# A change to a kernel

A Trainium2 kernel in raw Bass. Each change is traced through the code before it is run; then its result is given, and at the end why.

## The inputs

The reference program's inputs, by name, type and shape:

~~~text
x: float32 [16, 128, 256]
ctx_2048: float32 [16, 128, 256]
mask_BxS2_bk0: bool [16, 128]
L0_ffn_router_w: float32 [256, 16]
L0_ffn_router_b: float32 [16]
L0_ffn_expert_w: float32 [256, 256]
L0_ffn_expert_b: float32 [256]
L1_ffn_w_r: float32 [256]
L1_ffn_b_r: float32 []
L1_ffn_w1: float32 [256, 1024]
L1_ffn_b1: float32 [1024]
L1_ffn_w2: float32 [1024, 256]
L1_ffn_b2: float32 [256]
~~~

## The kernel

This version passes the check below. Parts that the changes do not touch are left out, as marked.

~~~python
from contextlib import ExitStack
import concourse.bass as bass
from concourse import mybir
F32 = mybir.dt.float32
BF16 = mybir.dt.bfloat16
I32 = mybir.dt.int32
U8 = mybir.dt.uint8
ALU = mybir.AluOpType
ACT = mybir.ActivationFunctionType
AX = mybir.AxisListType
P = 128
NB = 16
D = 256
NH = 8
C = P // NH
Q = 32
NU = NB // 2
STEPS = 2 * NH
NE = 16
KE = NB * P // NE
KT = P // 2
DF = 4 * D
NF = DF // P
NG = 4
EPS = 1e-5
MASKED = -1e30
SLOTS = 3
QROWS = 6 * C
SROWS = QROWS + 2
DIGITS = 15
DIGITS_A_TURN = 5
def build_program(nc, x, ctx_2048, mask, router_w, router_b, expert_w, expert_b,
                  w_r, b_r, w1, b1, w2, b2, out):
    with ExitStack() as stack:
        def sb(name, shape, dt=F32):
            return stack.enter_context(nc.sbuf_tensor(name, shape, dt))
        def bank(name):
            return stack.enter_context(nc.psum_tensor(name, [P, 512], F32))
        def sem(name):
            return stack.enter_context(nc.semaphore(name))
        q_parts_dram = nc.dram_tensor("q_parts_dram", (NU, 3, C, NH, 2 * D), BF16, kind="Internal").ap()
        k_parts_dram = nc.dram_tensor("k_parts_dram", (NU, 3, C, NH, 2 * D), BF16, kind="Internal").ap()
        xs = sb("xs", [P, NB, D])
        ctx = sb("ctx", [P, NB, D])
        ctx_stage = sb("ctx_stage", [P, 2, D])
        x_stage = sb("x_stage", [P, 2, D])
# ... lines 47 to 54 left out
        mv0 = sb("mv0", [P, 2, 2])
        st = sb("st", [P, 2, 6])
        var16 = sb("var16", [P, 2])
        rstd_q = sb("rstd_q", [P, 2])
        minus_half = sb("minus_half", [P, 2])
        qn = sb("qn", [P, 2, D])
        q_rest = sb("q_rest", [P, 2 * D])
        q_parts = sb("q_parts", [P, 3, 2 * D], BF16)
        k_rest = sb("k_rest", [P, 2 * D])
        k_parts = sb("k_parts", [P, 3, 2 * D], BF16)
# ... lines 65 to 67 left out
        high = sb("high", [P, 1])
# ... lines 69 to 80 left out
        eb_rows = sb("eb_rows", [P, D + NE])
        logits = sb("logits", [P, NB, NE])
        lg_max = sb("lg_max", [P, NB])
        lg_sum = sb("lg_sum", [P, NB])
        lg_inv = sb("lg_inv", [P, NB])
        st_probs = sb("st_probs", [P, 2, P])
        ident = sb("ident", [P, P])
        ident_bf = sb("ident_bf", [P, P], BF16)
        earlier = sb("earlier", [P, P])
        same_expert = sb("same_expert", [P, P], BF16)
        earlier_batch = sb("earlier_batch", [P, P], BF16)
        batch_of = sb("batch_of", [P, NH])
        free_i = sb("free_i", [P, P], I32)
# ... lines 94 to 105 left out
        junk = sb("junk", [P, 2, P])
        trial = sb("trial", [P, 2, 3], I32)
        thr = sb("thr", [P, 1], I32)
        cand = sb("cand", [P, 3], I32)
        taken = sb("taken", [P, 1], I32)
        count = sb("count", [P, 3], BF16)
        reached = sb("reached", [P, 3])
        digit = sb("digit", [P, 1])
        above = sb("above", [P, 2, P])
        equal = sb("equal", [P, 2, P])
        running = sb("running", [P, 2, P])
        totals = sb("totals", [P, 2], BF16)
        base = sb("base", [P, 2])
        need = sb("need", [P, 1])
        gated = sb("gated", [P, 2, P])
        gate = sb("gate", [P, NB])
        mask_u8 = sb("mask_u8", [P, NB, P], U8)
# ... lines 123 to 160 left out
        t1_bank = bank("t1_bank")
# ... lines 162 to 174 left out
        neg_loaded = [sem("s_neg_loaded0"), sem("s_neg_loaded1")]
        block = stack.enter_context(nc.Block())
        def is_first(u):
            return isinstance(u, int) and u == 0
        def is_n(u, n):
            return isinstance(u, int) and u == n
        def wait_apart(eng, semaphore, value):
            eng.wait_ge(semaphore, value)
            eng.sem_inc(s["passed"], 1)
        @block.sync
        def _(sp):
            x_rows = x.rearrange("b c n -> c b n")
            ctx_rows = ctx_2048.rearrange("b c n -> c b n")
            def load_stage(u):
                if not is_first(u):
                    sp.wait_ge(s["ctx_t"], u)
                    sp.wait_ge(s["k_split"], u)
                    sp.wait_ge(s["q_split"], u)
                sp.dma_start(ctx_stage[:, :, :], ctx_rows[:, bass.ds(2 * u, 2), :]).then_inc(s["staged"], 16)
                sp.dma_start(x_stage[:, :, :], x_rows[:, bass.ds(2 * u, 2), :]).then_inc(s["staged"], 16)
            def write_k_parts(u):
                sp.wait_ge(s["k_split"], u + 1)
                for part in range(3):
                    sp.dma_start(k_parts_dram[u, part].rearrange("d h n -> h d n"),
                                 k_parts[:, part, :]).then_inc(s["parts_written"], 16)
            def write_q_parts(u):
                sp.wait_ge(s["q_split"], u + 1)
                for part in range(3):
                    sp.dma_start(q_parts_dram[u, part].rearrange("d h n -> h d n"),
                                 q_parts[:, part, :]).then_inc(s["parts_written"], 16)
            def load_stacks(u, reused):
                slot = u % SLOTS
                wait_apart(sp, s["parts_written"], 96 * (u + 1))
                if not is_first(u):
                    wait_apart(sp, s["stacks_loaded"], 96 * u)
                if reused:
                    wait_apart(sp, s["scorest_ready"], STEPS * (u - SLOTS + 1))
                k_rows = k_parts_dram[u].rearrange("p d h n -> (p d) (h n)")
                q_rows = q_parts_dram[u].rearrange("p d h n -> p d (h n)")
                k_to = k_stack[:, slot].rearrange("p h b n -> p (h b n)")
                q_to = q_stack[:, slot].rearrange("p h b n -> p (h b n)")
                n = NH * 2 * D
                sp.dma_start(k_to[0:3 * C], k_rows).then_inc(s["stacks_loaded"], 16)
                sp.dma_start(k_to[3 * C:5 * C], k_rows[0:2 * C]).then_inc(s["stacks_loaded"], 16)
                sp.dma_start(k_to[5 * C:6 * C], k_rows[0:C]).then_inc(s["stacks_loaded"], 16)
                sp.dma_start(q_to[0:3 * C], q_rows[0:1].to_broadcast([3, C, n])).then_inc(s["stacks_loaded"], 16)
                sp.dma_start(q_to[3 * C:5 * C], q_rows[1:2].to_broadcast([2, C, n])).then_inc(s["stacks_loaded"], 16)
                sp.dma_start(q_to[5 * C:6 * C], q_rows[2]).then_inc(s["stacks_loaded"], 16)
            def load_neg_max(u, i):
                wait_apart(sp, s["neg_done"], 2 * u + i + 1)
                for part in range(2):
                    sp.dma_start(q_stack[QROWS + part:QROWS + part + 1, u % SLOTS, :, i, :],
                                 neg_max[:, i, part, :]).then_inc(neg_loaded[i], 16)
            def load_small():
                for half in range(2):
                    sp.dma_start(wr_moving[:, half, 0:D], expert_w[half * P:(half + 1) * P, :]).then_inc(s["w_small"], 16)
                    sp.dma_start(wr_moving[:, half, D:D + NE], router_w[half * P:(half + 1) * P, :]).then_inc(s["w_small"], 16)
                for dst, row in ((eb_rows[:, 0:D], expert_b), (eb_rows[:, D:D + NE], router_b),
                                 (wr_rows[:, :], w_r), (b2_rows[:, :], b2)):
                    sp.dma_start(dst, row.rearrange("(a n) -> a n", a=1).to_broadcast([P, row.shape[0]])).then_inc(s["w_small"], 16)
                sp.dma_start(br_rows[:, :], b_r.to_broadcast([P, 1])).then_inc(s["w_small"], 16)
                with nc.allow_non_contiguous_dma(reason="1024 single biases, one per partition and block"):
                    sp.dma_start(b1s[:, :], b1.rearrange("(k p) -> p k", p=P)).then_inc(s["w_big"], 16)
            load_stage(0)
            sp.dma_start(mask_u8[:, :, :], mask.rearrange("(a b) m -> a b m", a=1).to_broadcast([P, NB, P])).then_inc(s["mask_loaded"], 16)
            sp.wait_ge(s["ones_done"], 1)
            sp.dma_start(k_stack[QROWS:SROWS].rearrange("p s h b n -> p (s h) (b n)"),
                         ones_bf[:, :].unsqueeze(1).to_broadcast([2, SLOTS * NH, 2 * D])).then_inc(s["w_ones"], 16)
            write_k_parts(0)
            write_q_parts(0)
            load_stage(1)
            load_stacks(0, False)
            write_k_parts(1)
            write_q_parts(1)
            load_stage(2)
            load_stacks(1, False)
            sp.dma_start(xs[:, :, :], x_rows).then_inc(s["x_loaded"], 16)
            load_small()
            sp.dma_start(ctx[:, :, :], ctx_rows).then_inc(s["ctx_loaded"], 16)
            def unit(u, more_stage, more_parts, more_max, reused):
                load_neg_max(u, 1)
                if more_parts:
                    write_k_parts(u + 2)
                    write_q_parts(u + 2)
                    if more_stage:
                        load_stage(u + 3)
                    load_stacks(u + 2, reused)
                if more_max:
                    load_neg_max(u + 1, 0)
            unit(0, True, True, True, False)
            unit(1, True, True, True, True)
            with sp.Fori(2, NU - 3) as u:
                unit(u, True, True, True, True)
            unit(NU - 3, False, True, True, True)
            unit(NU - 2, False, False, True, True)
            unit(NU - 1, False, False, False, True)
            sp.wait_ge(s["scorest_ready"], STEPS * NU)
            sp.dma_start(w1s, w1.rearrange("(k p) f -> p k f", p=P)).then_inc(s["w_big"], 16)
            sp.dma_start(w2s, w2.rearrange("(k p) f -> p k f", p=P)).then_inc(s["w_big"], 16)
            def store(t):
                sp.wait_ge(s["f_out"], 2 * t + 2)
                sp.dma_start(out.rearrange("b t n -> t b n")[:, bass.ds(2 * t, 2), :],
                             out_rows[:, bass.ds(2 * t, 2), :]).then_inc(s["out_stored"], 16)
            with sp.Fori(0, NU) as t:
                store(t)
            sp.wait_ge(s["out_stored"], 16 * NU)
        @block.gpsimd
        def _(pool):
# ... lines 283 to 286 left out
            def rest_k(u):
                wait_apart(pool, s["k_high"], u + 1)
                pool.tensor_tensor(k_rest[:, :], ctx_stage[:, :, :].rearrange("p b n -> p (b n)"), k_parts[:, 0, :],
                                   ALU.subtract).then_inc(s["k_rest"], 1)
            def low_k(u):
                wait_apart(pool, s["k_mid"], u + 1)
                pool.tensor_tensor(k_parts[:, 2, :], k_rest[:, :], k_parts[:, 1, :], ALU.subtract).then_inc(s["k_split"], 1)
            def rest_q(u):
                wait_apart(pool, s["q_high"], u + 1)
                pool.tensor_tensor(q_rest[:, :], qn[:, :, :].rearrange("p b n -> p (b n)"), q_parts[:, 0, :],
                                   ALU.subtract).then_inc(s["q_rest"], 1)
            def low_q(u):
                wait_apart(pool, s["q_mid"], u + 1)
                pool.tensor_tensor(q_parts[:, 2, :], q_rest[:, :], q_parts[:, 1, :], ALU.subtract).then_inc(s["q_split"], 1)
            def inverse_root(dst, variance, work, factor, known, summed, ready, n):
                wait_apart(pool, s[known], n + 1)
                pool.tensor_scalar(work, variance, EPS, factor, ALU.add, ALU.mult).then_inc(s[summed], 1)
                wait_apart(pool, s[summed], n + 1)
                pool.tensor_tensor(dst, work, minus_half[:, 0:dst.shape[1]], ALU.pow).then_inc(s[ready], 1)
            def root_q(u):
                inverse_root(rstd_q[:, :], mv0[:, :, 1], var16[:, :], float(C), "stats_q", "var_q", "root_q", u)
            def root_rows(b, i):
                inverse_root(rstd[:, i:i + 1], mv[:, i, 1:2], var_eps[:, i:i + 1], 1.0, "stats1", "var1", "root1", b)
            def keep_rows(rows, b, i):
                pool.tensor_copy(xs[:, b, :], rows[:, i, :]).then_inc(s["kept"], 1)
# ... lines 312 to 324 left out
            def unit(u, first, parts, more_parts, last):
                if parts:
                    low_k(u + 2)
                    rest_q(u + 2)
                fill_values(2 * u + 1, u, 1, first)
                if parts:
                    low_q(u + 2)
                if not first:
                    root_rows(2 * u - 1, 1)
                    keep_rows(x_new, 2 * u - 1, 1)
                if not last:
                    fill_values(2 * u + 2, u + 1, 0, False)
                root_rows(2 * u, 0)
                keep_rows(x_new, 2 * u, 0)
                if more_parts:
                    rest_k(u + 3)
                    root_q(u + 3)
# ... lines 342 to 349 left out
            def c_roots(t):
                for i in range(2):
                    inverse_root(rstd[:, i:i + 1], mv[:, i, 1:2], var_eps[:, i:i + 1], 1.0,
                                 "c_stats", "c_var", "c_root", 2 * t + i)
# ... lines 354 to 374 left out
        def _(dve):
# ... lines 376 to 380 left out
            k = [0]
            def link(ins):
                k[0] += 1
                ins.then_inc(s["consts_done"], 1)
                dve.wait_ge(s["consts_done"], k[0])
            dve.tensor_copy(free_f[:, :], free_i[:, :])
            link(dve.tensor_copy(part_f[:, :], part_i[:, :]))
            dve.tensor_scalar(ident[:, :], free_f[:, :], part_f[:, 0:1], None, ALU.is_equal).then_inc(s["ident_done"], 1)
            dve.wait_ge(s["ident_done"], 1)
            def stats_q(u):
                if not is_first(u):
                    dve.wait_ge(s["q_split"], u)
                dve.wait_ge(s["staged"], 32 * (u + 1))
                for i in range(2):
                    dve.bn_stats(st[:, i, :], x_stage[:, i, :]).then_inc(s["bn_q"], 1)
                wait_apart(dve, s["bn_q"], 2 * u + 2)
                dve.bn_aggr(mv0[:, 0, :], st[:, 0, :])
                dve.bn_aggr(mv0[:, 1, :], st[:, 1, :]).then_inc(s["stats_q"], 1)
            stats_q(0)
            link(dve.tensor_scalar(earlier[:, :], free_f[:, :], part_f[:, 0:1], None, ALU.is_lt))
            dve.tensor_copy(ident_bf[:, :], ident[:, :])
            link(dve.tensor_scalar(work_i[:, :], free_i[:, :], 15, None, ALU.bitwise_and))
            link(dve.tensor_scalar(work_p[:, 0:1], part_i[:, :], 15, None, ALU.bitwise_and))
            link(dve.tensor_scalar(work_p[:, 1:2], part_i[:, :], 4, None, ALU.logical_shift_right))
            dve.tensor_copy(free_lo[:, :], work_i[:, :])
            dve.tensor_copy(part_lo[:, :], work_p[:, 0:1])
# ... lines 407 to 417 left out
            def maximum(step, b, h, i, first_h):
                if first_h:
                    dve.wait_ge(s["max_t"], b - 1)
                dve.wait_ge(s["scores_ready"], step + 1)
                dve.tensor_reduce(row_max[:, i, :, h], score_bank[h % 2][:, :].rearrange("p (m n) -> p m n", m=2),
                                  AX.X, ALU.max).then_inc(s["max_done"], 1)
            def neg_low(b, i):
                dve.wait_ge(s["neg_hi"], b + 1)
                dve.scalar_tensor_tensor(neg_max[:, i, 1, :], t0_bank[0:NH, 0:D], -1.0, neg_max[:, i, 0, :],
                                         ALU.mult, ALU.subtract).then_inc(s["neg_done"], 1)
            def scale_q(u):
                dve.wait_ge(s["root_q"], u + 1)
                for i in range(2):
                    ins = dve.tensor_scalar(qn[:, i, :], x_stage[:, i, :], mv0[:, i, 0:1], rstd_q[:, i:i + 1],
                                            ALU.subtract, ALU.mult)
                ins.then_inc(s["q_ready"], 1)
            def gather_parts(b, i):
                odd_heads = pv_bank[i][:, D:2 * D]
                dve.wait_ge(s["even_taken"], b + 1)
                dve.scalar_tensor_tensor(denom[:, i, :], odd_heads, low[:, 0:1], sum_high[:, i, :],
                                         ALU.mult, ALU.add).then_inc(s["div_step"], 1)
                dve.scalar_tensor_tensor(numer[:, i, :], odd_heads, high[:, 0:1], num_low[:, i, :],
                                         ALU.mult, ALU.add).then_inc(s["div_step"], 1)
            def invert(b, i):
                dve.wait_ge(s["div_step"], 5 * b + 1)
                dve.reciprocal(denom_inv[:, i, :], denom[:, i, :]).then_inc(s["div_step"], 1)
            def bring_over(b, i):
                wait_apart(dve, s["div_step"], 5 * b + 3)
                dve.stream_shuffle(out=denom_own[:, i, :], in_=denom_inv[:, i, :],
                                   mask=[(n + C) % Q for n in range(Q)]).then_inc(s["div_step"], 1)
                dve.wait_ge(s["div_step"], 5 * b + 4)
                dve.tensor_tensor(numer[:, i, :], numer[:, i, :], denom_own[:, i, :], ALU.mult).then_inc(s["div_step"], 1)
            def add_x1(b, i, first):
                dve.wait_ge(s["div_step"], 5 * b + 5)
                if is_n(b, 0):
                    dve.wait_ge(s["x_loaded"], 16)
                if not first:
                    dve.wait_ge(s["kept"], b - 1)
                dve.tensor_tensor(x_new[:, i, :], numer[:, i, :], xs[:, b, :], ALU.add).then_inc(s["x1_done"], 1)
                dve.wait_ge(s["x1_done"], b + 1)
                dve.bn_stats(st3[:, i, :], x_new[:, i, :]).then_inc(s["bn1"], 1)
                wait_apart(dve, s["bn1"], b + 1)
                dve.bn_aggr(mv[:, i, :], st3[:, i, :]).then_inc(s["stats1"], 1)
            def scale_rows(b, i, first):
                if not first:
                    dve.wait_ge(s["xn_t"], b - 1)
                dve.wait_ge(s["root1"], b + 1)
                dve.tensor_scalar(xn[:, i, :], x_new[:, i, :], mv[:, i, 0:1], rstd[:, i:i + 1],
                                  ALU.subtract, ALU.mult).then_inc(s["xn_ready"], 1)
            def take_yw(b):
                dve.wait_ge(s["yw_ready"], b + 1)
                if is_n(b, 0):
                    dve.wait_ge(s["w_small"], 16 * 9)
                dve.tensor_tensor(y[:, b, :], t1_bank[:, 0:D], eb_rows[:, 0:D], ALU.add)
                dve.tensor_tensor(logits[:, b, :], t1_bank[:, D:D + NE], eb_rows[:, D:D + NE], ALU.add).then_inc(s["yw_done"], 1)
            def unit(u, first, second, last, parts, more_parts):
                a, b = 2 * u - 1, 2 * u
                for j in range(STEPS):
                    if not last:
                        maximum(STEPS * (u + 1) + j, 2 * (u + 1) + j // NH, j % NH, j // NH, j % NH == 0)
                    if j == 1:
                        neg_low(2 * u + 1, 1)
                    if j == 1 and not first:
                        gather_parts(a, 1)
                    if j == 1 and parts:
                        scale_q(u + 2)
                    if j == 2 and not first:
                        invert(a, 1)
                    if j == 3 and not first:
                        bring_over(a, 1)
                    if j == 4 and not first:
                        add_x1(a, 1, second)
                    if j == 5 and not first:
                        take_yw(2 * u - 2)
                    if j == 6 and not first:
                        scale_rows(a, 1, second)
                    if j == 9 and not last:
                        neg_low(2 * u + 2, 0)
                    if j == 9:
                        gather_parts(b, 0)
                    if j == 10:
                        invert(b, 0)
                    if j == 11:
                        bring_over(b, 0)
                    if j == 12:
                        add_x1(b, 0, first)
                    if j == 13 and not first:
                        take_yw(a)
                    if j == 14:
                        scale_rows(b, 0, first)
                    if j == 15 and more_parts:
                        stats_q(u + 3)
            def split_first(u):
                high, middle = k_parts[:, 0, :], k_parts[:, 1, :]
                dve.wait_ge(s["k_high"], u + 1)
                dve.tensor_tensor(k_rest[:, :], ctx_stage[:, :, :].rearrange("p b n -> p (b n)"), high,
                                  ALU.subtract).then_inc(s["k_rest"], 1)
                scale_q(u)
                dve.wait_ge(s["k_mid"], u + 1)
                dve.tensor_tensor(k_parts[:, 2, :], k_rest[:, :], middle, ALU.subtract).then_inc(s["k_split"], 1)
                high, middle = q_parts[:, 0, :], q_parts[:, 1, :]
                dve.wait_ge(s["q_high"], u + 1)
                dve.tensor_tensor(q_rest[:, :], qn[:, :, :].rearrange("p b n -> p (b n)"), high,
                                  ALU.subtract).then_inc(s["q_rest"], 1)
                dve.wait_ge(s["q_mid"], u + 1)
                dve.tensor_tensor(q_parts[:, 2, :], q_rest[:, :], middle, ALU.subtract).then_inc(s["q_split"], 1)
            split_first(0)
            dve.wait_ge(s["mask_loaded"], 16)
            dve.tensor_scalar(mask_bias[:, :, :], mask_u8[0:1, :, :], -1.0, -MASKED, ALU.add, ALU.mult)
            dve.tensor_reduce(valid[:, :], mask_u8[:, :, :], AX.X, ALU.max)
            stats_q(1)
            split_first(1)
            for j in range(2):
# ... lines 531 to 549 left out
            unit(NU - 3, False, False, False, True, False)
            unit(NU - 2, False, False, False, False, False)
            unit(NU - 1, False, False, True, False, False)
            gather_parts(NB - 1, 1)
            invert(NB - 1, 1)
            bring_over(NB - 1, 1)
            add_x1(NB - 1, 1, False)
            take_yw(NB - 2)
            scale_rows(NB - 1, 1, False)
            take_yw(NB - 1)
            k[0] = n_consts
            dve.wait_ge(s["yw_done"], NB)
            link(dve.tensor_reduce(lg_max[:, :], logits[:, :, :], AX.X, ALU.max))
            dve.tensor_tensor(logits[:, :, :], logits[:, :, :], lg_max[:, :].unsqueeze(2).to_broadcast([P, NB, NE]),
                              ALU.subtract).then_inc(s["sh_exp"], 1)
            dve.wait_ge(s["sh_exp"], 2)
            link(dve.tensor_reduce(lg_sum[:, :], logits[:, :, :], AX.X, ALU.add))
            link(dve.reciprocal(lg_inv[:, :], lg_sum[:, :]))
            dve.tensor_tensor(logits[:, :, :], logits[:, :, :], lg_inv[:, :].unsqueeze(2).to_broadcast([P, NB, NE]),
                              ALU.mult).then_inc(s["sh_exp"], 1)
            dve.memset(thr[:, :], 0)
            dve.memset(taken[:, :], 0)
            dve.memset(trial[:, 0, :], 4 ** DIGITS)
            for n in range(3):
                dve.memset(cand[:, n:n + 1], (n + 1) * 4 ** (DIGITS - 1))
                ins = dve.memset(trial[:, 1, n:n + 1], (n + 1) * 4 ** (DIGITS - 1))
            ins.then_inc(s["cand_ready"], 1)
            dve.wait_ge(s["st_t"], 1)
            link(dve.tensor_copy(st_probs[:, :, :], t0_bank[:, 0:2 * P].rearrange("p (g t) -> p g t", g=2)))
            marks = junk, above, equal
            with dve.Fori(0, DIGITS // DIGITS_A_TURN) as turn:
                for n in (turn * DIGITS_A_TURN + r for r in range(DIGITS_A_TURN)):
                    dve.wait_ge(s["cand_ready"], 4 * n + 1)
                    for m in range(3):
                        ins = dve.tensor_scalar(marks[m][:, :, :], st_probs[:, :, :], cand[:, m:m + 1].bitcast(F32), None,
                                                ALU.is_ge, ALU.add, accum_out=count[:, m:m + 1])
                    ins.then_inc(s["counted"], 1)
                    dve.tensor_tensor(thr[:, :], thr[:, :], taken[:, :], ALU.bitwise_or)
                    dve.tensor_scalar(trial[:, :, :], trial[:, :, :], 2, None, ALU.logical_shift_right).then_inc(s["cand_ready"], 1)
                    dve.wait_ge(s["cand_ready"], 4 * n + 2)
                    dve.wait_ge(s["totalled"], n + 1)
                    dve.scalar_tensor_tensor(reached[:, :], t1_bank[:, 0:3], float(KE), trial[:, 0, :],
                                             ALU.is_ge, ALU.mult, accum_out=digit[:, :]).then_inc(s["cand_ready"], 1)
                    dve.wait_ge(s["cand_ready"], 4 * n + 3)
                    dve.tensor_copy(taken[:, :], digit[:, :]).then_inc(s["cand_ready"], 1)
                    dve.wait_ge(s["cand_ready"], 4 * n + 4)
                    dve.scalar_tensor_tensor(cand[:, :], trial[:, 1, :], thr[:, 0:1], taken[:, 0:1].to_broadcast([P, 3]),
                                             ALU.bitwise_or, ALU.bitwise_or).then_inc(s["cand_ready"], 1)
            link(dve.tensor_tensor(thr[:, :], thr[:, :], taken[:, :], ALU.bitwise_or))
            threshold = thr[:, :].bitcast(F32)
            dve.tensor_scalar(above[:, :, :], st_probs[:, :, :], threshold, None, ALU.is_gt, ALU.add,
                              accum_out=count[:, 0:1]).then_inc(s["counted"], 1)
            link(dve.tensor_scalar(equal[:, :, :], st_probs[:, :, :], threshold, None, ALU.is_equal))
            for g in range(2):
# ... lines 604 to 613 left out
            link(dve.tensor_tensor(above[:, :, :], above[:, :, :], equal[:, :, :], ALU.add))
            dve.tensor_tensor(gated[:, :, :], above[:, :, :], st_probs[:, :, :], ALU.mult).then_inc(s["gated_ready"], 1)
            dve.wait_ge(s["gate_t"], 1)
            link(dve.tensor_copy(gate[:, :], t0_bank[:, 0:NB]))
# ... lines 618 to 632 left out
            def c_scale(b, i, first):
                if not first:
                    dve.wait_ge(s["c_xn_t"], b - 1)
                dve.wait_ge(s["c_root"], b + 1)
                dve.tensor_scalar(xn[:, i, :], x_new[:, i, :], mv[:, i, 0:1], rstd[:, i:i + 1],
                                  ALU.subtract, ALU.mult).then_inc(s["c_xn"], 1)
            def d_scale(b, i, first):
                if not first:
                    dve.wait_ge(s["d_gath"], b - 1)
                dve.wait_ge(s["d_root"], b + 1)
                dve.tensor_scalar(z[:, i, :], x_new3[:, i, :], mv3[:, i, 0:1], rstd3[:, i:i + 1],
                                  ALU.subtract, ALU.mult).then_inc(s["d_z"], 1)
            def c_max(b, i):
                dve.wait_ge(s["c_scores"], b + 1)
                dve.tensor_reduce(sc_max[:, i:i + 1], c_bank[i][:, 256:384], AX.X, ALU.max).then_inc(s["c_max"], 1)
                dve.wait_ge(s["c_max"], b + 1)
                dve.tensor_scalar(sc_bias[:, i:i + 1], sc_max[:, i:i + 1], -(D ** -0.5), None,
                                  ALU.mult).then_inc(s["c_bias"], 1)
# ... lines 651 to 666 left out
            def d_stats(b, i):
                dve.wait_ge(s["c_x3"], b + 1)
                dve.bn_stats(st3[:, i, :], x_new3[:, i, :]).then_inc(s["d_bn"], 1)
                wait_apart(dve, s["d_bn"], b + 1)
                dve.bn_aggr(mv3[:, i, :], st3[:, i, :]).then_inc(s["d_stats"], 1)
            def d_score(b, i):
                dve.wait_ge(s["d_z"], b + 1)
                dve.tensor_tensor_reduce(out=z_work[:, i, :], in0=z[:, i, :], in1=wr_rows[:, :], scale=1.0, scalar=0.0,
                                         op0=ALU.mult, op1=ALU.add, accum_out=score0[:, i:i + 1]).then_inc(s["d_dot"], 1)
                dve.wait_ge(s["d_dot"], b + 1)
                dve.tensor_tensor(score[:, i:i + 1], score0[:, i:i + 1], br_rows[:, :], ALU.add).then_inc(s["d_score"], 1)
# ... lines 678 to 696 left out
            def f_take(t, first):
                if not first:
                    dve.wait_ge(s["f_sc"], 2 * t)
                dve.wait_ge(s["f_y"], t + 1)
                dve.tensor_tensor(taken_out[:, :], y_bank[:, 0:D], b2_rows[:, :], ALU.add).then_inc(s["f_taken"], 1)
            def f_add(b, i):
                dve.wait_ge(s["kept"], NB + b + 1)
                dve.wait_ge(s["f_sc"], b + 1)
                dve.tensor_tensor(out_rows[:, b, :], put_bank[i][:, 0:D], xs[:, b, :],
                                  ALU.add).then_inc(s["f_out"], 1)
# ... lines 707 to 746 left out
            def exponential(t, j, first):
                act.wait_ge(s["scorest_ready"], t + 1)
                if not first:
                    act.wait_ge(s["pv_done"], t - 3)
                act.activation(probs[:, j % 4, :], scoret_bank[j % 2][:, :], ACT.Exp).then_inc(s["exp_done"], 1)
            def neg_high(b, u, i):
                act.wait_ge(s["max_t"], b + 1)
                if not is_first(u):
                    act.wait_ge(neg_loaded[i], 32 * u)
                act.mul(neg_max[:, i, 0, :], t0_bank[0:NH, 0:D], -1.0).then_inc(s["neg_hi"], 1)
            def take_vt(u):
                act.wait_ge(s["ctx_t"], u + 1)
                act.copy(vt[:, bass.ds(2 * u, 2), :, :].rearrange("p b k c -> p (b k c)"),
                         t0_bank[:, :]).then_inc(s["vt_done"], 1)
            def high_k(u):
                if not is_first(u):
                    act.wait_ge(s["parts_written"], 96 * u)
                act.wait_ge(s["staged"], 32 * (u + 1))
                act.copy(k_parts[:, 0, :], ctx_stage[:, :, :].rearrange("p b n -> p (b n)")).then_inc(s["k_high"], 1)
            def mid_k(u):
                act.wait_ge(s["k_rest"], u + 1)
                act.copy(k_parts[:, 1, :], k_rest[:, :]).then_inc(s["k_mid"], 1)
            def high_q(u):
                act.wait_ge(s["q_ready"], u + 1)
                act.copy(q_parts[:, 0, :], qn[:, :, :].rearrange("p b n -> p (b n)")).then_inc(s["q_high"], 1)
            def mid_q(u):
                act.wait_ge(s["q_rest"], u + 1)
                act.copy(q_parts[:, 1, :], q_rest[:, :]).then_inc(s["q_mid"], 1)
            def take_even(b, i, first):
                act.wait_ge(s["pv_done"], NH * (b + 1))
                if not first:
                    act.wait_ge(s["div_step"], 5 * (b - 1))
                act.mul(sum_high[:, i, :], pv_bank[i][:, 0:D], high[:, 0:1])
                act.mul(num_low[:, i, :], pv_bank[i][:, 0:D], low[:, 0:1]).then_inc(s["even_taken"], 1)
            def take_xnt(b, i, first):
                act.wait_ge(s["xn_t"], b + 1)
                if not first:
                    act.wait_ge(s["yw_ready"], b - 1)
                act.copy(xnt[:, i].rearrange("p k t -> p (k t)"), t1_bank[:, 0:D]).then_inc(s["xnt_copied"], 1)
# ... lines 786 to 801 left out
            def unit(u, first, second, last, parts, more_parts):
                for j in range(STEPS):
                    exponential(STEPS * u + j, j, first and j < 4)
                    if j == 0 and not first:
                        take_even(2 * u - 1, 1, second)
                    if j == 0 and parts:
                        mid_k(u + 2)
                    if j == 0:
                        neg_high(2 * u + 1, u, 1)
                    if j == 2 and not first:
                        take_xnt(2 * u - 2, 0, second)
                    if j == 2 and parts:
                        high_q(u + 2)
                    if j == 4 and parts:
                        mid_q(u + 2)
                    if j == 6 and parts:
                        take_vt(u + 2)
                    if j == 8:
                        take_even(2 * u, 0, first)
                    if j == 9 and not last:
                        neg_high(2 * u + 2, u + 1, 0)
                    if j == 10 and not first:
                        take_xnt(2 * u - 1, 1, second)
                    if j == 13 and more_parts:
                        high_k(u + 3)
# ... lines 827 to 884 left out
        def _(pe):
# ... lines 886 to 919 left out
            def max_t(b, i):
                pe.wait_ge(s["max_done"], NH * (b + 1))
                for m in range(2):
                    ins = pe.transpose(t0_bank[0:NH, m * P:(m + 1) * P], row_max[:, i, m, :], ident[:, :])
                ins.then_inc(s["max_t"], 1)
            def ctx_t(u):
                pe.wait_ge(s["staged"], 32 * (u + 1))
                for i in range(2):
                    for k in range(2):
                        ins = pe.transpose(t0_bank[:, (2 * i + k) * P:(2 * i + k + 1) * P],
                                           ctx_stage[:, i, k * P:(k + 1) * P], ident[:, :])
                ins.then_inc(s["ctx_t"], 1)
            def xn_t(b, i):
                pe.wait_ge(s["xn_ready"], b + 1)
                for k in range(2):
                    ins = pe.transpose(t1_bank[:, k * P:(k + 1) * P], xn[:, i, k * P:(k + 1) * P], ident[:, :])
                ins.then_inc(s["xn_t"], 1)
            def yw(b, i):
                pe.wait_ge(s["xnt_copied"], b + 1)
                for k in range(2):
                    ins = pe.matmul(t1_bank[:, 0:D + NE], xnt[:, i, k, :], wr_moving[:, k, :],
                                    start=(k == 0), stop=(k == 1))
                ins.then_inc(s["yw_ready"], 1)
# ... lines 943 to 958 left out
            def unit(u, first, second, last, parts):
                for j in range(STEPS):
                    if j < STEPS - 2:
                        scores_t(STEPS * u + j + 2, u, j + 2, True)
                    elif not last:
                        scores_t(STEPS * (u + 1) + j - 14, u + 1, j - 14, True)
                    if not last:
                        if j == 0:
                            pe.wait_ge(s["stacks_loaded"], 96 * (u + 2))
                        scores(STEPS * (u + 1) + j, u + 1, j // NH, j % NH, STEPS * (u + 1) + j - 1)
                    if j == 0:
                        pe.wait_ge(s["neg_done"], 2 * u + 1)
                        max_t(2 * u + 1, 1)
                    if j == 8 and not last:
                        if parts:
                            pe.wait_ge(s["vt_done"], u + 3)
                        else:
                            pe.wait_ge(s["neg_done"], 2 * u + 2)
                        max_t(2 * u + 2, 0)
                    values(STEPS * u + j, 2 * u + j // NH, j, first)
                    if j == 0 and not first:
                        if not second:
                            pe.wait_ge(s["yw_done"], 2 * u - 2)
                        xn_t(2 * u - 2, 0)
                    if j == 4 and not first:
                        if second:
                            pe.wait_ge(s["w_small"], 16 * 9)
                        yw(2 * u - 2, 0)
                    if j == 4 and parts:
                        pe.wait_ge(s["neg_done"], 2 * u + 2)
                        ctx_t(u + 2)
                    if j == 8 and not first:
                        pe.wait_ge(s["yw_done"], 2 * u - 1)
                        xn_t(2 * u - 1, 1)
                    if j == 11 and not first:
                        yw(2 * u - 1, 1)
# ... lines 995 to 1004 left out
                yw(b, i)
            pe.wait_ge(s["sh_exp"], 3)
            for g in range(2):
                ins = pe.transpose(t0_bank[:, g * P:(g + 1) * P],
                                   logits[:, NH * g:NH * (g + 1), :].rearrange("p b e -> p (b e)"), ident[:, :])
            ins.then_inc(s["st_t"], 1)
            with pe.Fori(0, DIGITS // DIGITS_A_TURN) as turn:
                for n in (turn * DIGITS_A_TURN + r for r in range(DIGITS_A_TURN)):
                    pe.wait_ge(s["counted"], n + 1)
                    pe.matmul(t1_bank[:, 0:3], same_expert[:, :], count[:, :], start=True, stop=True).then_inc(s["totalled"], 1)
            pe.wait_ge(s["counted"], DIGITS + 1)
            pe.matmul(t1_bank[:, 3:4], same_expert[:, :], count[:, 0:1], start=True, stop=True).then_inc(s["gt_total"], 1)
            pe.wait_ge(s["eq_counted"], 1)
            pe.matmul(t1_bank[:, 4:6], earlier_batch[:, :], totals[:, :], start=True, stop=True)
            pe.matmul(t1_bank[:, 6:7], same_expert[:, :], totals[:, 0:1], start=True, stop=True).then_inc(s["eq_total"], 1)
            pe.wait_ge(s["gated_ready"], 1)
            for g in range(2):
                ins = pe.matmul(t0_bank[:, NH * g:NH * (g + 1)], gated[:, g, :], batch_of[:, :], start=True, stop=True)
            ins.then_inc(s["gate_t"], 1)
            def hidden(t, h):
                for k in range(2):
                    ins = pe.matmul(hid_bank[h // 4][:, (h % 4) * P:(h % 4 + 1) * P], w1s[:, k, h * P:(h + 1) * P],
                                    zg[:, k, bass.ds(P * t, P)], start=(k == 0), stop=(k == 1))
                ins.then_inc(s["f_h"], 1)
            def turn(v, c, d, f, o):
# ... lines 1030 to 1064 left out
                if d:
                    for i in range(2):
                        b = 2 * v - 2 + i
                        pe.wait_ge(s["d_score"], b + 1)
                        if not is_n(v, 1):
                            pe.wait_ge(s["d_zg"], b - 1)
                        pe.transpose(d_bank[i][:, 0:P], score[:, i:i + 1].to_broadcast([P, P]), ident[:, :]).then_inc(s["d_row"], 1)
                if f:
                    for h in range(4, 6):
# ... lines 1074 to 1076 left out
                        pe.wait_ge(s["c_exp"], 2 * v + i + 1)
                        pe.transpose(c_bank[i][:, 384:512], attn[:, i, :], ident[:, :]).then_inc(s["c_attn_t"], 1)
                if f:
                    for h in range(6, 8):
                        hidden(t, h)
                if c:
                    for i in range(2):
                        b = 2 * v + i
                        pe.wait_ge(s["c_attnt"], b + 1)
                        pe.matmul(c_bank[i][:, 0:D], attn_t[:, i, :], ctx[:, b, :], start=True, stop=True).then_inc(s["c_read"], 1)
                if d:
                    for i in range(2):
                        b = 2 * v - 2 + i
# ... lines 1090 to 1114 left out
_INS = ['x', 'ctx_2048', 'mask_BxS2_bk0', 'L0_ffn_router_w', 'L0_ffn_router_b', 'L0_ffn_expert_w',
        'L0_ffn_expert_b', 'L1_ffn_w_r', 'L1_ffn_b_r', 'L1_ffn_w1', 'L1_ffn_b1', 'L1_ffn_w2', 'L1_ffn_b2']
_OUTS = [((16, 128, 256), 'float32')]
def kernel(**inputs):
# ... lines 1119 to 1124 left out
    for name in _INS:
# ... lines 1126 to 1129 left out
        args.append(nc.dram_tensor(f"in_{name}_dram", a.shape, _mybir.dt.from_np(a.dtype), kind="ExternalInput").ap())
    for i, (shape, dtype) in enumerate(_OUTS):
        dt = _mybir.dt.from_np(_np.dtype(dtype))
        args.append(nc.dram_tensor(f"out_{i}_dram", shape, dt, kind="ExternalOutput").ap())
# ... lines 1134 to 1137 left out
~~~

## The check

Each version is built for the chip and then run in the instruction-level simulator with its race detector on. The run must end, and the outputs must be finite and agree with the reference within bounds. A version can fail by a data race, a semaphore race, a deadlock, NaN or inf, wrong values, a read of memory that it has not written, or a refusal by the build. The simulator fills memory that was never written with NaN and refuses most reads of bytes that still belong to an earlier tile. The race detector takes semaphore waits and drains, with what follows from them, as order. Queue order serves between TensorE's matmuls and transposes, except in the row-tile case below; on another engine it does not order a compute instruction's write after an earlier compute instruction's read, whatever the distance. It also counts as data races, when nothing orders them, two engines on one PSUM bank and 32-partition quadrant, reads included; two matmuls from different row tiles of one tiling mode into one bank and quadrant; and two Pool instructions in which different Q7 cores both read or both write the same 16 partitions, the cores being counted from each operand's start partition. A wait on an engine's compute instruction covers its earlier compute instructions. Most reads of SBUF or PSUM bytes last written under another tensor's name are refused, padding included.

## Change 1, to the kernel above

~~~diff
--- before.py
+++ after.py
@@ -28,7 +28,8 @@
 QROWS = 6 * C
 SROWS = QROWS + 2
 DIGITS = 15
-DIGITS_A_TURN = 5
+HIGH_DIGITS = 7
+DIGITS_A_TURN = 4
 def build_program(nc, x, ctx_2048, mask, router_w, router_b, expert_w, expert_b,
                   w_r, b_r, w1, b1, w2, b2, out):
     with ExitStack() as stack:
@@ -84,6 +85,7 @@
         lg_sum = sb("lg_sum", [P, NB])
         lg_inv = sb("lg_inv", [P, NB])
         st_probs = sb("st_probs", [P, 2, P])
+        st_high = sb("st_high", [P, 2, P], BF16)
         ident = sb("ident", [P, P])
         ident_bf = sb("ident_bf", [P, P], BF16)
         earlier = sb("earlier", [P, P])
@@ -113,6 +115,7 @@
         digit = sb("digit", [P, 1])
         above = sb("above", [P, 2, P])
         equal = sb("equal", [P, 2, P])
+        high_marks = [m[:, 0, :].bitcast(BF16).rearrange("p (g t) -> p g t", g=2) for m in (junk, above, equal)]
         running = sb("running", [P, 2, P])
         totals = sb("totals", [P, 2], BF16)
         base = sb("base", [P, 2])
@@ -192,6 +195,8 @@
                     sp.wait_ge(s["q_split"], u)
                 sp.dma_start(ctx_stage[:, :, :], ctx_rows[:, bass.ds(2 * u, 2), :]).then_inc(s["staged"], 16)
                 sp.dma_start(x_stage[:, :, :], x_rows[:, bass.ds(2 * u, 2), :]).then_inc(s["staged"], 16)
+            def load_x(u):
+                sp.dma_start(xs[:, bass.ds(2 * u, 2), :], x_rows[:, bass.ds(2 * u, 2), :]).then_inc(s["x_loaded"], 16)
             def write_k_parts(u):
                 sp.wait_ge(s["k_split"], u + 1)
                 for part in range(3):
@@ -248,18 +253,20 @@
             write_q_parts(1)
             load_stage(2)
             load_stacks(1, False)
-            sp.dma_start(xs[:, :, :], x_rows).then_inc(s["x_loaded"], 16)
+            sp.wait_ge(neg_loaded[0], 32)
+            load_x(0)
             load_small()
-            sp.dma_start(ctx[:, :, :], ctx_rows).then_inc(s["ctx_loaded"], 16)
-            def unit(u, more_stage, more_parts, more_max, reused):
+            def unit(u, more_stage, more_parts, more_x, reused):
                 load_neg_max(u, 1)
+                if more_x:
+                    load_x(u + 1)
                 if more_parts:
                     write_k_parts(u + 2)
                     write_q_parts(u + 2)
                     if more_stage:
                         load_stage(u + 3)
                     load_stacks(u + 2, reused)
-                if more_max:
+                if more_x:
                     load_neg_max(u + 1, 0)
             unit(0, True, True, True, False)
             unit(1, True, True, True, True)
@@ -269,6 +276,7 @@
             unit(NU - 2, False, False, True, True)
             unit(NU - 1, False, False, False, True)
             sp.wait_ge(s["scorest_ready"], STEPS * NU)
+            sp.dma_start(ctx[:, :, :], ctx_rows).then_inc(s["ctx_loaded"], 16)
             sp.dma_start(w1s, w1.rearrange("(k p) f -> p k f", p=P)).then_inc(s["w_big"], 16)
             sp.dma_start(w2s, w2.rearrange("(k p) f -> p k f", p=P)).then_inc(s["w_big"], 16)
             def store(t):
@@ -396,7 +404,28 @@
                 wait_apart(dve, s["bn_q"], 2 * u + 2)
                 dve.bn_aggr(mv0[:, 0, :], st[:, 0, :])
                 dve.bn_aggr(mv0[:, 1, :], st[:, 1, :]).then_inc(s["stats_q"], 1)
+            def scale_q(u):
+                dve.wait_ge(s["root_q"], u + 1)
+                for i in range(2):
+                    ins = dve.tensor_scalar(qn[:, i, :], x_stage[:, i, :], mv0[:, i, 0:1], rstd_q[:, i:i + 1],
+                                            ALU.subtract, ALU.mult)
+                ins.then_inc(s["q_ready"], 1)
+            def split_first(u):
+                high, middle = k_parts[:, 0, :], k_parts[:, 1, :]
+                dve.wait_ge(s["k_high"], u + 1)
+                dve.tensor_tensor(k_rest[:, :], ctx_stage[:, :, :].rearrange("p b n -> p (b n)"), high,
+                                  ALU.subtract).then_inc(s["k_rest"], 1)
+                scale_q(u)
+                dve.wait_ge(s["k_mid"], u + 1)
+                dve.tensor_tensor(k_parts[:, 2, :], k_rest[:, :], middle, ALU.subtract).then_inc(s["k_split"], 1)
+                high, middle = q_parts[:, 0, :], q_parts[:, 1, :]
+                dve.wait_ge(s["q_high"], u + 1)
+                dve.tensor_tensor(q_rest[:, :], qn[:, :, :].rearrange("p b n -> p (b n)"), high,
+                                  ALU.subtract).then_inc(s["q_rest"], 1)
+                dve.wait_ge(s["q_mid"], u + 1)
+                dve.tensor_tensor(q_parts[:, 2, :], q_rest[:, :], middle, ALU.subtract).then_inc(s["q_split"], 1)
             stats_q(0)
+            split_first(0)
             link(dve.tensor_scalar(earlier[:, :], free_f[:, :], part_f[:, 0:1], None, ALU.is_lt))
             dve.tensor_copy(ident_bf[:, :], ident[:, :])
             link(dve.tensor_scalar(work_i[:, :], free_i[:, :], 15, None, ALU.bitwise_and))
@@ -425,12 +454,6 @@
                 dve.wait_ge(s["neg_hi"], b + 1)
                 dve.scalar_tensor_tensor(neg_max[:, i, 1, :], t0_bank[0:NH, 0:D], -1.0, neg_max[:, i, 0, :],
                                          ALU.mult, ALU.subtract).then_inc(s["neg_done"], 1)
-            def scale_q(u):
-                dve.wait_ge(s["root_q"], u + 1)
-                for i in range(2):
-                    ins = dve.tensor_scalar(qn[:, i, :], x_stage[:, i, :], mv0[:, i, 0:1], rstd_q[:, i:i + 1],
-                                            ALU.subtract, ALU.mult)
-                ins.then_inc(s["q_ready"], 1)
             def gather_parts(b, i):
                 odd_heads = pv_bank[i][:, D:2 * D]
                 dve.wait_ge(s["even_taken"], b + 1)
@@ -447,10 +470,9 @@
                                    mask=[(n + C) % Q for n in range(Q)]).then_inc(s["div_step"], 1)
                 dve.wait_ge(s["div_step"], 5 * b + 4)
                 dve.tensor_tensor(numer[:, i, :], numer[:, i, :], denom_own[:, i, :], ALU.mult).then_inc(s["div_step"], 1)
-            def add_x1(b, i, first):
+            def add_x1(b, u, i, first):
                 dve.wait_ge(s["div_step"], 5 * b + 5)
-                if is_n(b, 0):
-                    dve.wait_ge(s["x_loaded"], 16)
+                dve.wait_ge(s["x_loaded"], 16 * (u + 1))
                 if not first:
                     dve.wait_ge(s["kept"], b - 1)
                 dve.tensor_tensor(x_new[:, i, :], numer[:, i, :], xs[:, b, :], ALU.add).then_inc(s["x1_done"], 1)
@@ -486,7 +508,7 @@
                     if j == 3 and not first:
                         bring_over(a, 1)
                     if j == 4 and not first:
-                        add_x1(a, 1, second)
+                        add_x1(a, u - 1, 1, second)
                     if j == 5 and not first:
                         take_yw(2 * u - 2)
                     if j == 6 and not first:
@@ -500,28 +522,13 @@
                     if j == 11:
                         bring_over(b, 0)
                     if j == 12:
-                        add_x1(b, 0, first)
+                        add_x1(b, u, 0, first)
                     if j == 13 and not first:
                         take_yw(a)
                     if j == 14:
                         scale_rows(b, 0, first)
                     if j == 15 and more_parts:
                         stats_q(u + 3)
-            def split_first(u):
-                high, middle = k_parts[:, 0, :], k_parts[:, 1, :]
-                dve.wait_ge(s["k_high"], u + 1)
-                dve.tensor_tensor(k_rest[:, :], ctx_stage[:, :, :].rearrange("p b n -> p (b n)"), high,
-                                  ALU.subtract).then_inc(s["k_rest"], 1)
-                scale_q(u)
-                dve.wait_ge(s["k_mid"], u + 1)
-                dve.tensor_tensor(k_parts[:, 2, :], k_rest[:, :], middle, ALU.subtract).then_inc(s["k_split"], 1)
-                high, middle = q_parts[:, 0, :], q_parts[:, 1, :]
-                dve.wait_ge(s["q_high"], u + 1)
-                dve.tensor_tensor(q_rest[:, :], qn[:, :, :].rearrange("p b n -> p (b n)"), high,
-                                  ALU.subtract).then_inc(s["q_rest"], 1)
-                dve.wait_ge(s["q_mid"], u + 1)
-                dve.tensor_tensor(q_parts[:, 2, :], q_rest[:, :], middle, ALU.subtract).then_inc(s["q_split"], 1)
-            split_first(0)
             dve.wait_ge(s["mask_loaded"], 16)
             dve.tensor_scalar(mask_bias[:, :, :], mask_u8[0:1, :, :], -1.0, -MASKED, ALU.add, ALU.mult)
             dve.tensor_reduce(valid[:, :], mask_u8[:, :, :], AX.X, ALU.max)
@@ -553,7 +560,7 @@
             gather_parts(NB - 1, 1)
             invert(NB - 1, 1)
             bring_over(NB - 1, 1)
-            add_x1(NB - 1, 1, False)
+            add_x1(NB - 1, NU - 1, 1, False)
             take_yw(NB - 2)
             scale_rows(NB - 1, 1, False)
             take_yw(NB - 1)
@@ -576,25 +583,29 @@
             ins.then_inc(s["cand_ready"], 1)
             dve.wait_ge(s["st_t"], 1)
             link(dve.tensor_copy(st_probs[:, :, :], t0_bank[:, 0:2 * P].rearrange("p (g t) -> p g t", g=2)))
-            marks = junk, above, equal
-            with dve.Fori(0, DIGITS // DIGITS_A_TURN) as turn:
-                for n in (turn * DIGITS_A_TURN + r for r in range(DIGITS_A_TURN)):
-                    dve.wait_ge(s["cand_ready"], 4 * n + 1)
-                    for m in range(3):
-                        ins = dve.tensor_scalar(marks[m][:, :, :], st_probs[:, :, :], cand[:, m:m + 1].bitcast(F32), None,
-                                                ALU.is_ge, ALU.add, accum_out=count[:, m:m + 1])
-                    ins.then_inc(s["counted"], 1)
-                    dve.tensor_tensor(thr[:, :], thr[:, :], taken[:, :], ALU.bitwise_or)
-                    dve.tensor_scalar(trial[:, :, :], trial[:, :, :], 2, None, ALU.logical_shift_right).then_inc(s["cand_ready"], 1)
-                    dve.wait_ge(s["cand_ready"], 4 * n + 2)
-                    dve.wait_ge(s["totalled"], n + 1)
-                    dve.scalar_tensor_tensor(reached[:, :], t1_bank[:, 0:3], float(KE), trial[:, 0, :],
-                                             ALU.is_ge, ALU.mult, accum_out=digit[:, :]).then_inc(s["cand_ready"], 1)
-                    dve.wait_ge(s["cand_ready"], 4 * n + 3)
-                    dve.tensor_copy(taken[:, :], digit[:, :]).then_inc(s["cand_ready"], 1)
-                    dve.wait_ge(s["cand_ready"], 4 * n + 4)
-                    dve.scalar_tensor_tensor(cand[:, :], trial[:, 1, :], thr[:, 0:1], taken[:, 0:1].to_broadcast([P, 3]),
-                                             ALU.bitwise_or, ALU.bitwise_or).then_inc(s["cand_ready"], 1)
+            link(dve.tensor_copy(st_high[:, :, :], st_probs[:, :, :].bitcast(BF16)[:, :, 1:2 * P:2]))
+            def find_digit(n, keys, marks):
+                dve.wait_ge(s["cand_ready"], 4 * n + 1)
+                for m in range(3):
+                    ins = dve.tensor_scalar(marks[m][:, :, :], keys[:, :, :], cand[:, m:m + 1].bitcast(F32), None,
+                                            ALU.is_ge, ALU.add, accum_out=count[:, m:m + 1])
+                ins.then_inc(s["counted"], 1)
+                dve.tensor_tensor(thr[:, :], thr[:, :], taken[:, :], ALU.bitwise_or)
+                dve.tensor_scalar(trial[:, :, :], trial[:, :, :], 2, None, ALU.logical_shift_right).then_inc(s["cand_ready"], 1)
+                dve.wait_ge(s["cand_ready"], 4 * n + 2)
+                dve.wait_ge(s["totalled"], n + 1)
+                dve.scalar_tensor_tensor(reached[:, :], t1_bank[:, 0:3], float(KE), trial[:, 0, :],
+                                         ALU.is_ge, ALU.mult, accum_out=digit[:, :]).then_inc(s["cand_ready"], 1)
+                dve.wait_ge(s["cand_ready"], 4 * n + 3)
+                dve.tensor_copy(taken[:, :], digit[:, :]).then_inc(s["cand_ready"], 1)
+                dve.wait_ge(s["cand_ready"], 4 * n + 4)
+                dve.scalar_tensor_tensor(cand[:, :], trial[:, 1, :], thr[:, 0:1], taken[:, 0:1].to_broadcast([P, 3]),
+                                         ALU.bitwise_or, ALU.bitwise_or).then_inc(s["cand_ready"], 1)
+            for n in range(HIGH_DIGITS):
+                find_digit(n, st_high, high_marks)
+            with dve.Fori(0, (DIGITS - HIGH_DIGITS) // DIGITS_A_TURN) as turn:
+                for r in range(DIGITS_A_TURN):
+                    find_digit(turn * DIGITS_A_TURN + HIGH_DIGITS + r, st_probs, [junk, above, equal])
             link(dve.tensor_tensor(thr[:, :], thr[:, :], taken[:, :], ALU.bitwise_or))
             threshold = thr[:, :].bitcast(F32)
             dve.tensor_scalar(above[:, :, :], st_probs[:, :, :], threshold, None, ALU.is_gt, ALU.add,
@@ -1008,10 +1019,14 @@
                 ins = pe.transpose(t0_bank[:, g * P:(g + 1) * P],
                                    logits[:, NH * g:NH * (g + 1), :].rearrange("p b e -> p (b e)"), ident[:, :])
             ins.then_inc(s["st_t"], 1)
-            with pe.Fori(0, DIGITS // DIGITS_A_TURN) as turn:
-                for n in (turn * DIGITS_A_TURN + r for r in range(DIGITS_A_TURN)):
-                    pe.wait_ge(s["counted"], n + 1)
-                    pe.matmul(t1_bank[:, 0:3], same_expert[:, :], count[:, :], start=True, stop=True).then_inc(s["totalled"], 1)
+            def total(n):
+                pe.wait_ge(s["counted"], n + 1)
+                pe.matmul(t1_bank[:, 0:3], same_expert[:, :], count[:, :], start=True, stop=True).then_inc(s["totalled"], 1)
+            for n in range(HIGH_DIGITS):
+                total(n)
+            with pe.Fori(0, (DIGITS - HIGH_DIGITS) // DIGITS_A_TURN) as turn:
+                for r in range(DIGITS_A_TURN):
+                    total(turn * DIGITS_A_TURN + HIGH_DIGITS + r)
             pe.wait_ge(s["counted"], DIGITS + 1)
             pe.matmul(t1_bank[:, 3:4], same_expert[:, :], count[:, 0:1], start=True, stop=True).then_inc(s["gt_total"], 1)
             pe.wait_ge(s["eq_counted"], 1)
~~~

### Trace

1. Hunks in order.
- Constants: `HIGH_DIGITS = 7`, `DIGITS_A_TURN` goes from 5 to 4.
- New SBUF tensor `st_high` [128,2,128] BF16; `high_marks` are BF16 views of `junk`, `above`, `equal`.
- SP: `load_x(u)` loads two rows of `xs`, +16 on `x_loaded`. The single `xs` load goes. `load_x(0)` follows a new `wait_ge(neg_loaded[0], 32)`, and `load_x(u + 1)` sits in `unit` after `load_neg_max(u, 1)`.
- SP: the `ctx` load moves behind `scorest_ready >= STEPS * NU`.
- DVE: `scale_q` and `split_first` are defined earlier, and `split_first(0)` runs right after `stats_q(0)`.
- DVE: `add_x1(b, u, i, first)` waits for `x_loaded >= 16 * (u + 1)` every time.
- DVE and PE: the digit search becomes 7 unrolled digits plus a loop of 2 turns of 4. The first seven compare `st_high`.

2. Space. `st_high` adds 2*128*2 = 512 bytes per partition. Growth is small; the total cannot be formed from the printed lines.

3. Digit arithmetic. Is a comparison on the high half exact for seven digits? `cand` starts at (n+1)*4**14, so digit 0 is at bits 29-28. Each digit shifts by 2, so digit 6 is at bits 17-16. Every candidate through digit 6 has its low 16 bits zero, and `thr` holds only earlier digits. For positive probabilities, full >= cand equals high half >= cand. The view `bitcast(BF16)[:, :, 1:2*P:2]` picks 128 odd half-words, the upper ones of little-endian words, for each of 2 groups. The conversion to fp32 inside DVE is exact. This closes.

4. Trip counts. (15 - 7) // 4 = 2; n is 0..6, then 7..10, then 11..14. `counted` reaches 15 and the later wait is `DIGITS + 1` = 16 after the `above` pass. `cand_ready` is waited on at 4n+1, which for n = 7 is 29 = 1 + 4*7, reached after digit 6's last increment. PE uses the same sequence for `totalled`. The counts agree.

5. Scratch. `m[:, 0, :].bitcast(BF16)` is 256 elements and is rearranged to [128,2,128], inside the same tensor name. It is SBUF, so a 2-byte output is legal. Nothing reads the marks as BF16. `above` and `equal` are rewritten whole as fp32 before they are used. From one digit to the next the writes are ordered: PE waits on `counted` and DVE waits on `totalled`. `st_high` is written by a linked copy before digit 0 reads it, and that copy reads `st_probs` after its own link. `count` counts at most 256, exact in BF16. No fault here.

6. `split_first(0)` moved. It waits for `k_high` 1, `root_q` 1, `k_mid` 1, `q_high` 1 and `q_mid` 1. `high_k(0)` needs `staged` 32, loaded first by SP. `root_q(0)` needs `stats_q`, already incremented. The preludes of ACT and Pool are left out, so a dependence of theirs on a later DVE constant cannot be seen. `split_first` uses no `link`, so the `consts_done` numbering is unchanged, and `ident_done` still comes first.

7. `sp.wait_ge(neg_loaded[0], 32)`. Who issues the load of (0, 0)? The printed SP code never does, yet `neg_high` waits for `32 * u` at u = 1, so a left-out line on another queue must issue it. It needs `neg_done` 1, hence the scores of unit 0, and `load_stacks(0)` was issued earlier. No cycle shows. `load_small` is awaited only from `take_yw(0)` and `yw(0)`, in unit 1.

8. `ctx` load. The printed reader is the matmul in `turn`, after the attention units. The line that waits for `ctx_loaded` is left out (in `turn` or nearby). SP reaches the load after all scores, without waiting for anything of phase C. No cycle shows.

9. Bytes of `xs`. `load_x(u)` writes rows 2u, 2u+1; `keep_rows` writes row b only after `stats1` for b, which follows `add_x1`. The rows of the next load are disjoint. The remaining question is whether the wait proves that these rows have landed.

10. `x_loaded` at the first trip. SP issues `load_x(0)`, the small loads, then in `unit(0)` `load_neg_max(0, 1)`, waiting for `neg_done >= 2`, then `load_x(1)`. DVE raises `neg_done` to 2 in `neg_low(1, 1)` at j == 1 of unit 0. It waits for `x_loaded >= 16` in `add_x1(0, 0, 0, True)` at j == 12. Between the issue of `load_x(0)` and that of `load_x(1)`, is there a wait for the first to finish? SP waits only for `neg_done`. That does not depend on `x_loaded`, since the first DVE wait on it comes eleven steps later. Both DMAs may therefore be in flight when DVE waits for 16.

11. Does the common queue help? The Trainium skill's DMA page says that completion is not FIFO per issuing engine, and that when two DMAs in flight share one semaphore, partial increments of the later can fill the earlier one's count. Each load posts 16 increments from up to 16 engines. Fifteen of `load_x(0)` and one of `load_x(1)` make 16 while part of rows 0-1 is still missing. Nothing printed closes this.

12. Middle trip, u = 3. `load_x(4)` is issued after `neg_done >= 8`, raised at j == 1 of DVE unit 3. By then DVE has observed only `x_loaded >= 48` (unit 2, j == 12), which covers loads 0..2. `load_x(3)` was issued in SP unit 2 and may still be open. The wait for 64 at j == 12 can be met by a mix of loads 3 and 4. SP's other waits (`k_split`, `q_split`, `ctx_t`, `parts_written`, `stacks_loaded`, `scorest_ready`) do not pass through `add_x1` of rows 6, 7. For the last, u = 7, no later load exists, and 128 is the full total, so that wait is sound.

13. Comparison with the other streams. `load_stacks` waits for `stacks_loaded >= 96 * u` before it issues again; `load_stage` waits for `ctx_t`, which implies `staged`; `load_neg_max(u + 1, i)` follows `neg_high`, which waited for `neg_loaded[i]`. Each has the transfers of its earlier calls finished before an increment of the next call is possible. `x_loaded` alone lacks such a chain.

14. Weighing. The digit search, views, counts and moved split close as far as the lines show. The left-out preludes leave a small possibility of a stall. The fault found is structural: `wait_ge(s["x_loaded"], 16 * (u + 1))` can be met by increments of two unordered DMAs from the first trip on. The unproved `xs` read is a consequence of it; the ambiguous wait itself is met first. The forecast is a semaphore race.

Verdict before the run: it fails with a semaphore race (chance of passing: 17 in 100).

### Result

The version failed with a semaphore race.

~~~text
SemaphoreRace: DVE (I-988) waits for semaphore $103 s_x_loaded >= 16, which can be met by SP (I-102) (incremented it to 16) and also by SP (I-117) (incremented it to 32): on hardware the wait may pass after either.
~~~

## Trying a fix

Step 10 found this: `s_x_loaded` >= 16 is the DVE wait in `add_x1`, SP's I-102 is `load_x(0)` and I-117 is `load_x(1)`. The repair must prove load u finished before load u + 1 is issued; SP's `unit` does that for every trip.

~~~diff
--- before.py
+++ after.py
@@ -260,4 +260,5 @@
                 load_neg_max(u, 1)
                 if more_x:
+                    sp.wait_ge(s["x_loaded"], 16 * (u + 1))
                     load_x(u + 1)
                 if more_parts:
~~~

Before `load_x(u + 1)` exactly u + 1 loads have been issued, so SP's wait for 16 * (u + 1) needs all of them and can always be met. The next increments then come after those that the DVE wait counts, in the unrolled trips and in the loop. No tensor or semaphore is added. The remaining risk is a fault hidden behind this one, in the moved `split_first(0)`, the left-out preludes or the BF16 search; it is small beside the closed chain. Chance of passing: 84 in 100.

The patched version failed with a data race.

~~~text
RaceCondition: Single-core race (core 0)
READ(ctx) without proper synchronization with prior op WRITE(ctx) that updates s_ctx_loaded to 16, but this READ only waited on s_ctx_loaded >= 0. The prior op is SDMA packets on HWDGE queue of SP (qSPDynamicHW) engines 0,1,2,3,4,5,6,7,8,9,10,11,12,13,14,15 (#162 on engine 0).
Prior Instruction I-376 :  SP DMACopy wait:S[s_scorest_ready]>=128 out=[dt.float32@ctx_set:[[4096, 128], [256, 16], [1, 256]]] in=[dt.float32@in_ctx_2048_dram_set:[[256, 128], [32768, 16], [1, 256]]] queue=qSPDynamicHW mode=Copy oob_is_err=True cce_op=AluOpType.bypass single_packet=False ant_dge_precooked=True  update:S[s_ctx_loaded]+=16
[cut]
~~~

### A second try, on top of the first

The first fault is gone; one that it hid now shows. SP's I-376 writes `ctx` and raises `s_ctx_loaded` to 16; the READ waited only for >= 0. The message is cut before its reader, likely PE's `ctx[:, b, :]` matmul in `turn`. No printed line waits on `ctx_loaded`. Formerly that DMA preceded later stack loads, for which PE waits, on the same queue; that order likely covered the read. The change put the DMA behind `scorest_ready` >= 128, after all stack loads, so the cover is gone. PE needs its own wait for 16. Placed before `gated_ready`, it precedes every matmul of the turns and whatever follows `gate_t`; a wait at the one printed matmul would miss an earlier left-out reader.

~~~diff
--- before.py
+++ after.py
@@ -1034,4 +1034,5 @@
             pe.matmul(t1_bank[:, 4:6], earlier_batch[:, :], totals[:, :], start=True, stop=True)
             pe.matmul(t1_bank[:, 6:7], same_expert[:, :], totals[:, 0:1], start=True, stop=True).then_inc(s["eq_total"], 1)
+            pe.wait_ge(s["ctx_loaded"], 16)
             pe.wait_ge(s["gated_ready"], 1)
             for g in range(2):
~~~

One DMA raises `ctx_loaded`, so 16 is its full count and nothing can mix with it. SP issues it after all 128 score steps without waiting for phase C, so PE's new wait can be met and adds no cycle. PE's later reads, and DVE work after `gate_t`, then follow the load. The risk is that the cut message names a left-out reader on an engine not ordered behind PE here, or that a further fault was hidden. Chance of passing: 83 in 100.

The patched version passed the check.

The run confirms that the two added waits together suffice; the first alone left the `ctx` race (nothing was run on a chip). Both waits order a real transfer, so the patch cures. The first try's "must" is too strict: a `load_x(u + 1)` ordered after the DVE wait that counts load u would be safe as well. That the reader is PE's matmul in `turn` remains a guess at left-out lines. `load_x(1)` can no longer overlap `load_x(0)`, and PE's gate matmuls now wait for `ctx`, which they do not read; a wait before the first reader of `ctx` would spare them, but the printed lines do not show which reader is first.

## Why change 1 failed

Two rules decide the case. The message gives the first: a wait for a count must not be one that different sets of increments, of transfers that nothing orders, can meet. The Trainium skill's DMA page gives the hardware reason: engines finish independently, and a later DMA's early increments can fill an earlier one's count. Before the change a single `xs` load had one total of 16, so the wait was exact. A chip could be harmed, since `add_x1` could read rows of `xs` that have not fully landed (not run).

The second rule is that a read of bytes that a DMA on SP's queue writes needs a wait that proves this DMA complete. The place of the `ctx` load ahead of later awaited stack loads likely gave that order before; moved behind them, it needs another wait that proves it complete before its reader.

The trace in hindsight. The forecast of a semaphore race was right, and steps 10 and 11 decided it. Step 12's numbers (8, 48, 64) recount correctly, but its "may still be open" is false. `neg_done >= 8` needs `max_t(7, 1)`, before which PE waits for `stacks_loaded >= 480`. That count includes `load_stacks(4)`, which SP issues after `load_x(3)` on the same queue. By the Trainium skill's DMA page, its loads of `k_stack` use all 16 engines, and each engine's increment lands only after that engine's earlier writes, so `load_x(3)` has finished. The same chain covers every load that a later one follows, except `load_x(0)`: before `load_x(1)`, PE has waited only for stack loads issued ahead of `load_x(0)`. That is the pair in the message, so step 12's mix of loads 3 and 4 and step 14's "from the first trip on" reach too far. Step 13's "`x_loaded` alone lacks such a chain" is false: `store` issues its DMAs with no wait on `out_stored` between them, harmless because the printed wait is for the full `16 * NU`. Step 7's "awaited only from `take_yw(0)` and `yw(0)`" is unsupported, because `load_small` also increments `w_big`, whose wait is not printed.

Step 8 took for granted a left-out wait for `ctx_loaded`. The first try's run showed that the reported read had no such wait, so the step missed a second fault. The patched version passed, so the stall that step 6 left open did not occur, and the digit search of steps 3 to 5 held in the check.

To carry over. When one DMA load is split into several that increment one semaphore, and a consumer waits for intermediate totals, check that each load beyond such a total is issued only after the loads that the total counts are known complete, or after the consumer's wait for it, directly or through a chain of waits. When a DMA is moved later in its queue, find the printed wait that proves it complete before its reader, and do not assume one in left-out lines.
